# A change to a kernel

A Trainium2 kernel in raw Bass. Each change is traced through the code before it is run; then its result is given, and at the end why.

## The inputs

From the reference program:

~~~python
kernel_name = 'mk_decoder_preln_d1_seqx_r4_39f440'
~~~

The reference program's inputs, by name, type and shape:

~~~text
x: float32 [16, 128, 256]
ctx_1024: float32 [16, 128, 256]
L0_attn_W_qkv: float32 [256, 768]
L0_attn_W_proj: float32 [256, 256]
L0_attn_b_proj: float32 [256]
L0_attn_lambda_q1: float32 [8]
L0_attn_lambda_k1: float32 [8]
L0_attn_lambda_q2: float32 [8]
L0_attn_lambda_k2: float32 [8]
L0_attn_subln_w: float32 [16]
L0_xattn_Wq: float32 [256, 256]
L0_xattn_bq: float32 [256]
L0_xattn_Wk: float32 [256, 256]
L0_xattn_bk: float32 [256]
L0_xattn_Wv: float32 [256, 256]
L0_xattn_bv: float32 [256]
L0_xattn_Wf: float32 [256, 256]
L0_xattn_bf: float32 [256]
L0_ffn_router_w: float32 [256, 16]
L0_ffn_expert_bias: float32 [16]
L0_ffn_shared_w1: float32 [1, 256, 1024]
L0_ffn_shared_w2: float32 [1, 256, 1024]
L0_ffn_shared_w3: float32 [1, 1024, 256]
L0_ffn_routed_w1: float32 [16, 256, 256]
L0_ffn_routed_w2: float32 [16, 256, 256]
L0_ffn_routed_w3: float32 [16, 256, 256]
~~~

## The kernel

This version passes the check below. Parts that the changes do not touch are left out, as marked.

~~~python
from contextlib import ExitStack
import numpy as np
import concourse.bass as bass
from concourse import mybir
ALU = mybir.AluOpType
ACT = mybir.ActivationFunctionType
F32 = mybir.dt.float32
BF16 = mybir.dt.bfloat16
I32 = mybir.dt.int32
U32 = mybir.dt.uint32
AX_X = mybir.AxisListType.X
ds = bass.ds
P = 128
NB, D = 16, 256
T = NB * P
KT = D // P
H, HD = 16, 8
VD = 2 * HD
VP = 32
# ... lines 20 to 25 left out
NE, RH, SH = 16, 256, 1024
NT = (2 * T + NE * (P - 1)) // P
ZT, EL = 4, 4
CB = 4
NC = NB // CB
CT = CB * P
# ... lines 32 to 46 left out
FS = SH // P
# ... lines 48 to 83 left out
        self.eng, self.sem, self.n = eng, sem, 0
# ... lines 85 to 89 left out
def decoder_layer(nc, x, ctx_1024, W_qkv, W_proj, b_proj, lq1, lk1, lq2, lk2, subln_w,
                  Wq, bq, Wk, bk, Wv, bv, Wf, bf, router_w, expert_bias,
                  sw1, sw2, sw3, rw1, rw2, rw3, out, qk_parts, x_slots, y_rows):
    es = ExitStack()
    with es:
        def sem(name):
            return es.enter_context(nc.semaphore(name))
        ps = es.enter_context(nc.psum_tensor("ps", [P, 8, 512], F32))
        arena = es.enter_context(nc.sbuf_tensor("arena", [P, 53200], F32))
        BASE = 16512
        def at(offset, name, shape, dt=F32):
            return nc.alloc_sbuf_tensor_at(name, shape, dt, offset=BASE + offset)
# ... lines 102 to 104 left out
            def put(self, name, shape, dt=F32):
                size = int(np.prod(shape[1:])) * (2 if dt is BF16 else 4)
                tile = at(self.offset, name, shape, dt)
                self.offset += -(-size // 32) * 32
                assert self.offset <= self.end, (name, self.offset, self.end)
                return tile
        X = at(0, "X", [P, NB, D])
        small = Shelf(16384, 20480)
        ident = small.put("ident", [P, P])
# ... lines 114 to 142 left out
        Vp = at(77824, "Vp", [P, 2, CB, H, VP])
# ... lines 144 to 161 left out
        A_T = at(139264, "A_T", [P, KT, D])
        M_T = at(141312, "M_T", [P, KT, D])
        bv_x = at(143360, "bv_x", [P, KT, P])
        Cx = at(144384, "Cx", [P, NB, D])
        Ob = at(160768, "Ob", [P, NB, 2, 4, 2, VD])
        part = [at(o, f"part{i}", [P, 3, 4, CT], BF16) for i, o in enumerate((177152, 160768))]
        rest = at(189440, "rest", [P, 2, CT])
        oT = at(193536, "oT", [P, 2, CB, 2, P])
        Wraw = at(201728, "Wraw", [P, 4, KT, D])
        Wqk_in = at(133120, "Wqk_in", [P, KT, 2 * D])
        zero = at(209920, "zero", [P, D])
        spare = at(210976, "spare", [P, NT, W - D])
        U = at(160768, "U", [P, NB, D])
        kT = at(177152, "kT", [P, NC, KT, CT])
        W3s = at(28672, "W3s", [P, FS, D])
        W1s = at(61440, "W1s", [P, KT, SH])
        W2s = at(69632, "W2s", [P, KT, SH])
        xT3 = [at(o, f"xT3_{c}", [P, KT, CT]) for c, o in enumerate((36864, 40960, 133120, 129024))]
        hTs = at(45056, "hTs", [P, FS, CT])
        sil = at(137216, "sil", [P, 2, CT])
        XN = at(110592, "XN", [P, NB, W])
        fo = [at(o, f"fo{i}", [P, CB, D]) for i, o in enumerate((201728, 144384))]
        pr_ = at(205824, "pr_", [P, CB, P])
# ... lines 185 to 191 stand in the diff
        expert_of = choice.put("expert_of", [1, NT], I32)
        routing = Shelf(193536, 209920)
        sel, eq, first, second, both, slot = (
            routing.put(n, [P, NB, NE]) for n in ("sel", "eq", "first", "second", "both", "slot"))
        before = routing.put("before", [P, NB + 1, NE])
        e_less = routing.put("e_less", [P, NE, NE])
        ended = routing.put("ended", [P, NT, NE])
        ones = routing.put("ones", [P, P])
        earlier = routing.put("earlier", [P, P])
        top = routing.put("top", [P, NB])
        back, tiles, first_tile, end_tile = (
            routing.put(n, [P, NE]) for n in ("back", "tiles", "first_tile", "end_tile"))
        tiles_i = routing.put("tiles_i", [P, NE], I32)
        tile_no = routing.put("tile_no", [P, NT])
        W12 = at(144384, "W12", [P, NE, KT, 2 * RH])
# ... lines 207 to 212 stand in the diff
        yo = at(209920, "yo", [P, 2, D])
        yg = at(144384, "yg", [P, NB, 2, D])
        V = Own(nc.vector, sem("vector_order"))
        G = Own(nc.gpsimd, sem("gpsimd_order"))
        x_in = [sem(f"x_in{c}") for c in range(NC)]
        ctx_in = [sem(f"ctx_in{c}") for c in range(NC)]
        Wqk_loaded, Wv_loaded, later_in = sem("Wqk_loaded"), sem("Wv_loaded"), sem("later_in")
        shared_in, router_in, routed_in = sem("shared_in"), sem("router_in"), sem("routed_in")
        filled, ident_made, identb_made = sem("filled"), sem("ident_made"), sem("identb_made")
        mpart_cleared, k_ones, v_ones = sem("mpart_cleared"), sem("k_ones"), sem("v_ones")
        wqk_put = sem("wqk_put")
        qk_made, firsts, rests, seconds, thirds = (sem(n) for n in ("qk_made", "firsts", "rests", "seconds", "thirds"))
        v_made, vt_put = sem("v_made"), sem("vt_put")
        parts_stored = [sem(f"parts_stored{c}") for c in range(NC)]
        packed = [sem(f"packed{u}") for u in range(UNITS)]
        scored, maxed, chained, parted, m_turned, m_copied = (
            sem(n) for n in ("scored", "maxed", "chained", "parted", "max_turned", "max_copied"))
        m_put = [sem(f"max_put{q}") for q in range(4)]
        s_done, exped, pv_done, o_turned, inverted, weighed, combined = (
            sem(n) for n in ("s_done", "exped", "pv_done", "o_turned", "inverted", "weighed", "combined"))
        lifted, wf_turned, wf_put, a_made, a_put, b_made, b_put, m_made, m_put_ = (
            sem(n) for n in ("lifted", "wf_turned", "wf_put", "a_made", "a_put", "b_made", "b_put", "m_made", "m_put"))
        lam_summed, lam_exped, lam_made, wp_made = (sem(n) for n in ("lam_summed", "lam_exped", "lam_made", "wp_made"))
        o_clipped, o_squared, o_summed, bp_added, o_normed, o_made = (
            sem(n) for n in ("o_clipped", "o_squared", "o_summed", "bp_added", "o_normed", "o_made"))
        ctx_turned, cT_put, keys_made, kT_put, vals_made, u_put = (
            sem(n) for n in ("ctx_turned", "cT_put", "keys_made", "kT_put", "vals_made", "u_put"))
        x_added, ctx_added, s_made, nm_made, p_exped, p_turned, pT_put = (
            sem(n) for n in ("x_added", "ctx_added", "s_made", "nm_made", "p_exped", "p_turned", "pT_put"))
# ... lines 242 to 247 stand in the diff
            sem(n) for n in ("router_consts", "chosen_both", "ranked", "slotted", "experts_known"))
        scattered = [sem(f"scattered{p}") for p in range(2)]
        fetched = [sem(f"fetched{p}") for p in range(2)]
        stored = [sem(f"stored{p}") for p in range(2)]
        r_turned, xt_put, r_raised, r_acted, r_gated, r_flipped, ht_put, r_lowered, y_put = (
            sem(n) for n in ("r_turned", "xt_put", "r_raised", "r_acted", "r_gated", "r_flipped", "ht_put", "r_lowered",
                             "y_put"))
        rows_back = [sem(f"rows_back{c}") for c in range(NC)]
        rows_known, spare_made = sem("rows_known"), sem("spare_made")
        routed_added, out_stored = sem("routed_added"), sem("out_stored")
        LATER = 16 * (3 + 2 + 4 + 16 + 4)
        def rows(t, c):
            return t[:, c * CB:(c + 1) * CB]
        def batch(s):
            return s // CS * CB + s % CB
        def parts_of(q, part_):
            return mpart[:, q, 0:6 * HU].rearrange("p (m i a h) -> p i a m h", m=2, i=3, a=2)[:, part_, :, :, :]
        def attn_of(c):
            return Ob[:, c * CB:(c + 1) * CB, :, :, :, :].rearrange("p b a k i d -> p (b a k i) d")
        def wide(v):
            return v[:, :].unsqueeze(1).to_broadcast([P, NB, NE])
        def per_token(v):
            return v.unsqueeze(2).to_broadcast([P, NB, NE])
# ... lines 271 to 278 left out
        def tensor_program():
            t = nc.tensor
            def turn(N, n, bank, tile):
                for j in range(CB):
                    t.wait_ge(N.normed, CB * n + j + 1)
                    for k in range(KT):
                        lo = (j % 2 * KT + k) * P
                        r = t.transpose(ps[:, bank + j // 2, lo:lo + P], tile[:, j, k * P:(k + 1) * P], ident[:, :])
# ... lines 287 to 298 left out
            def values(c, i):
# ... lines 300 to 309 left out
                r.then_inc(v_made, 1)
            def scores(s, a):
# ... lines 312 to 319 left out
                for h in range(4):
                    for m in range(2):
                        rr = slice(MG * m, MG * m + KQ)
                        r = t.matmul(ps[:, b + m, h * P:(h + 1) * P], Qp[u][rr, 4 * a + h, lo:lo + P],
                                     Kp[u][rr, 4 * a + h, lo:lo + P], start=True, stop=True, tile_position=(MG * m, 0))
# ... lines 325 to 330 left out
            def exps(s, a):
# ... lines 332 to 338 left out
                for h in range(4):
                    for m in range(2):
                        rr = slice(MG * m, MG * m + KM)
                        r = t.matmul(ps[:, 2 + m, h * P:(h + 1) * P], Kp[u][rr, 4 * a + h, lo:lo + P],
                                     Qp[u][rr, 4 * a + h, lo:lo + P], start=True, stop=True, tile_position=(MG * m, 0))
                r.then_inc(s_done, 1)
            def pv(s, a):
# ... lines 346 to 351 left out
                for h in range(4):
                    r = t.matmul(ps[VP * h:VP * (h + 1), 4, a * 2 * P:(a + 1) * 2 * P],
                                 Vp[:, s // CS % 2, s % CB, s // CB % 2 * HU + 4 * a + h, :],
                                 prob[:, n:n + 2, h * P:(h + 1) * P],
                                 start=True, stop=True, tile_position=(0, VP * h))
                r.then_inc(pv_done, 1)
            def turn_wf():
                t.wait_ge(later_in, LATER)
                t.wait_ge(vt_put, 2 * 2 + 1)
                for e in range(KT):
                    for k in range(KT):
                        r = t.transpose(ps[:, 6, k * D + e * P:k * D + (e + 1) * P],
                                        Wraw[:, 3, e, k * P:(k + 1) * P], ident[:, :])
# ... lines 365 to 389 left out
            def turn_context(c, bank):
# ... lines 391 to 400 left out
                for j in range(CB):
                    for k in range(KT):
                        lo = (j % 2 * KT + k) * P
                        r = t.transpose(ps[:, bank + j // 2, lo:lo + P], Cx[:, c * CB + j, k * P:(k + 1) * P], ident[:, :])
# ... lines 405 to 426 left out
            def project_o(c, i, bank):
# ... lines 428 to 434 left out
                if c == 3:
                    t.wait_ge(logits_put, 1)
# ... lines 437 to 467 left out
                    if (s, a) in places:
                        i = places.index((s, a))
                        project_values(c, i, 6 + i)
                for c, places in OUT_AT.items():
                    if (s, a) in places:
                        i = places.index((s, a))
                        project_o(c, i, 6 + i)
                for c in range(INSIDE):
                    if (s, a) == ROWS_AT[c]:
                        if c == 0:
                            t.wait_ge(cT_put, 2 * 3)
                        if c == 1:
                            t.wait_ge(kT_put, KT * NC)
                        turn(norm, NC + c, 6, xn)
                    if (s, a) == SCORES_AT[c]:
                        cross_scores(c)
                    if (s, a) == TURN_P_AT[c]:
                        if c == 0:
                            t.wait_ge(kT_put, KT * 3)
                        turn_p(c)
                    if (s, a) == WEIGH_AT[c]:
                        weigh_values(c)
            def route_logits(c):
# ... lines 491 to 501 stand in the diff
                    t.wait_ge(norm3.put, 2 * (c + 1))
                for i, w in enumerate((W1s, W2s)):
                    if n:
                        t.wait_ge((silued, gated)[i], n)
                    for k in range(KT):
                        r = t.matmul(ps[:, i, :], w[:, k, f * P:(f + 1) * P], xT3[c][:, k, :],
                                     start=(k == 0), stop=(k == KT - 1))
                    r.then_inc((gates_in, ups_made)[i], 1)
            def down(c, j):
                n = CB * c + j
                if j == 0:
                    t.wait_ge(gated, FS * (c + 1))
                if n >= 2:
                    t.wait_ge(shared_added, n - 1)
                for f in range(FS):
                    r = t.matmul(ps[:, 2 + j % 2, 0:D], hTs[:, f, j * P:(j + 1) * P], W3s[:, f, :],
                                 start=(f == 0), stop=(f == FS - 1))
                r.then_inc(down_made, 1)
            def cross_scores(c):
                t.wait_ge(norm.put, 2 * (NC + c + 1))
                t.wait_ge(kT_put, 2 * (c + 1))
                for j in range(CB):
                    for k in range(KT):
# ... lines 525 to 527 left out
            def turn_p(c):
                t.wait_ge(p_exped, c + 1)
                for j in range(CB):
                    r = t.transpose(ps[:, 7, j * P:(j + 1) * P], pr_[:, j, :], ident[:, :])
# ... lines 532 to 540 left out
            def turn_x(n):
# ... lines 542 to 545 left out
                for k in range(KT):
                    r = t.transpose(ps[:, p, k * P:(k + 1) * P], xg[:, p, k * P:(k + 1) * P], ident[:, :])
                r.then_inc(r_turned, 1)
            def raise_(n):
                p = n % 2
                e = t.value_load(expert_of[0:1, n:n + 1], min_val=0, max_val=NE - 1)
# ... lines 552 to 558 left out
            def flip(n):
# ... lines 560 to 563 left out
                for k in range(KT):
                    r = t.transpose(ps[:, 4 + p, k * P:(k + 1) * P], sa[:, p, k * P:(k + 1) * P], ident[:, :])
                r.then_inc(r_flipped, 1)
            def lower(n):
                p = n % 2
                e = t.value_load(expert_of[0:1, n:n + 1], min_val=0, max_val=NE - 1)
# ... lines 570 to 577 left out
            for _ in range(WARM):
                t.transpose(ps[:, 0, 0:P], ident[:, :], ident[:, :])
# ... lines 580 to 598 left out
                if s + LEAD < STEPS:
                    scores(s + LEAD, 0)
                if s:
                    pv(s - 1, 1)
                between(s, 0)
                exps(s, 1)
                if s + LEAD < STEPS:
                    scores(s + LEAD, 1)
                pv(s, 0)
                if s + LEAD - 1 < STEPS:
                    turn_max(s + LEAD - 1)
                between(s, 1)
            pv(STEPS - 1, 1)
            t.wait_ge(o_turned, STEPS)
            t.wait_ge(router_in, 32)
            t.wait_ge(shared_in, 48)
            t.wait_ge(exped, 2 * STEPS)
            t.wait_ge(maxed, 2 * STEPS)
            turn(norm3, 0, 4, rows(XN, 0))
            up(0, 0)
            t.wait_ge(norm3.put, 2)
            turn(norm, NC + 2, 4, xn)
            t.wait_ge(x_added, 2 * (NC - 1))
# ... lines 622 to 627 stand in the diff
                project_values(NC - 1, i, 2 + i)
            for i in range(2):
                project_o(NC - 1, i, 4 + i)
            up(0, 3)
            weigh_values(2)
            t.wait_ge(x_added, 2 * NC)
            turn(norm3, 1, 4, rows(XN, 1))
            up(0, 4)
            t.wait_ge(norm3.put, 4)
            turn(norm, NC + 3, 4, xn)
            t.wait_ge(fo_put, CB * 3)
            up(0, 5)
# ... lines 640 to 645 stand in the diff
            turn(norm3, 2, 4, rows(XN, 2))
            t.wait_ge(u_put, 2 * NC)
# ... lines 648 to 654 stand in the diff
            t.wait_ge(logits_put, NC - 1)
# ... lines 656 to 662 stand in the diff
            t.matmul(ps[:, 6, 0:NB * NE], earlier[:, :], flat(both), start=True, stop=False)
            t.matmul(ps[:, 6, 0:NB * NE], ones[:, :], before[:, 0:NB, :].rearrange("p b e -> p (b e)"),
                     start=False, stop=True)
            t.matmul(ps[:, 7, 0:NE], ones[:, :], before[:, NB, :], start=True, stop=True).then_inc(ranked, 1)
            for f in (6, 7):
                up(1, f)
            for j in range(CB):
                down(1, j)
            for f in range(FS):
                up(2, f)
            for j in range(CB):
                down(2, j)
            t.wait_ge(experts_known, 1)
            t.wait_ge(slotted, 1)
            t.wait_ge(routed_in, 16 * 3 * (NE // EL))
            t.wait_ge(shared_added, CB * (NC - 1))
            turn_x(0)
            turn_x(1)
            raise_(0)
            turn_x(2)
            raise_(1)
            flip(0)
            for n in range(NT - 1):
# ... lines 686 to 693 left out
            for f in range(FS):
                up(NC - 1, f)
            for j in range(CB):
                down(NC - 1, j)
        def vector_program():
# ... lines 699 to 829 left out
                        sum_o(c)
                    if (s, a) in ROOT_AT[c]:
                        root_o(ROOT_AT[c].index((s, a)))
                    if (s, a) == NORM_AT[c]:
                        norm_o(c)
                    if (s, a) == OT_AT[c]:
                        turn_attn(c)
                    if (s, a) == ADD_AT[c]:
                        add_o(c, 6)
                for c in range(INSIDE):
                    if (s, a) == STATS_AT[c]:
                        v.wait_ge(x_added, 2 * (c + 1))
                        stats(norm, NC + c, c)
                    if (s, a) == NORMAL_AT[c]:
                        normalize(norm, NC + c, c, xn)
                    if (s, a) == MAX_AT[c]:
                        max_cross(c)
                    if (s, a) == FO_AT[c]:
                        put_fo(c)
            def max_cross(c):
                v.wait_ge(s_made, c + 1)
                V.mark(v.tensor_reduce(nm[:, :], ps[:, 6, :].rearrange("p (j t) -> p j t", j=CB), AX_X, ALU.max, negate=True))
                V.settle()
# ... lines 853 to 860 stand in the diff
                    v.wait_ge(ctx_added, CB)
                V.mark(v.reciprocal(den[:, :], den[:, :]))
                V.settle()
                for j in range(CB):
                    v.wait_ge(f_made, 2 * c + j // 2 + 1)
                    v.scalar_tensor_tensor(fo[c % 2][:, j, :], ps[:, 6 + j // 2, j % 2 * D:(j % 2 + 1) * D], den[:, j:j + 1],
                                           bf_b[:, :], ALU.mult, ALU.add).then_inc(fo_put, 1)
            def add_cross(c):
                v.wait_ge(ctx_added, CB * (c + 1))
                for i in range(2):
                    v.wait_ge(gelued, 2 * c + i + 1)
                    xi = X[:, c * CB + 2 * i:c * CB + 2 * i + 2, :]
                    v.tensor_tensor(xi, xi, fo[c % 2][:, 2 * i:2 * i + 2, :], ALU.add).then_inc(x_done, 1)
            def gate_up(c, f):
                n = FS * c + f
                v.wait_ge(silued, n + 1)
                v.wait_ge(ups_made, n + 1)
                if c and f == 0:
                    v.wait_ge(down_made, CB * c)
                v.tensor_tensor(hTs[:, f, :], sil[:, f % 2, :], ps[:, 1, :], ALU.mult).then_inc(gated, 1)
            def add_shared(c, j):
                v.wait_ge(down_made, CB * c + j + 1)
                xj = X[:, c * CB + j, :]
                v.tensor_tensor(xj, ps[:, 2 + j % 2, 0:D], xj, ALU.add).then_inc(shared_added, 1)
            def choose(chosen):
                step(v.tensor_reduce(top[:, :], sel[:, :, :], AX_X, ALU.max))
                step(v.tensor_tensor(eq[:, :, :], sel[:, :, :], per_token(top[:, :]), ALU.is_equal))
                step(v.tensor_tensor(eq[:, :, :], eq[:, :, :], wide(back), ALU.mult))
                step(v.tensor_reduce(top[:, :], eq[:, :, :], AX_X, ALU.max))
                step(v.tensor_tensor(chosen[:, :, :], eq[:, :, :], per_token(top[:, :]), ALU.is_equal))
            def route():
                v.wait_ge(router_consts, 1)
                v.wait_ge(sigmoided, 1)
# ... lines 894 to 900 stand in the diff
                for b in range(NB):
                    if b == 1:
                        gate_up(1, 4)
                    if b == 9:
                        gate_up(1, 5)
                    r = v.tensor_tensor(before[:, b + 1, :], before[:, b, :], both[:, b, :], ALU.add)
                    if b < NB - 1:
                        step(r)
                r.then_inc(chosen_both, 1)
                v.wait_ge(ranked, 1)
                step(v.tensor_scalar(tiles_i[:, :], ps[:, 7, 0:NE], float(P - 1), None, ALU.add))
                step(v.tensor_scalar(tiles_i[:, :], tiles_i[:, :], 7, None, ALU.logical_shift_right))
                gate_up(1, 6)
                step(v.tensor_copy(tiles[:, :], tiles_i[:, :]))
                step(v.tensor_scalar(e_less[:, :, :], e_less[:, :, :], 0.0, None, ALU.is_gt))
                step(v.tensor_tensor(e_less[:, :, :], e_less[:, :, :], tiles[:, :].unsqueeze(1).to_broadcast([P, NE, NE]),
                                     ALU.mult))
                step(v.tensor_reduce(first_tile[:, :], e_less[:, :, :], AX_X, ALU.add))
                step(v.tensor_tensor(end_tile[:, :], first_tile[:, :], tiles[:, :], ALU.add))
                step(v.tensor_scalar(first_tile[:, :], first_tile[:, :], float(P), None, ALU.mult))
                step(v.tensor_tensor(slot[:, :, :], ps[:, 6, 0:NB * NE].rearrange("p (b e) -> p b e", b=NB),
                                     wide(first_tile), ALU.add))
                gate_up(1, 7)
# ... lines 924 to 930 left out
                for i, chosen in enumerate((first, second)):
                    v.wait_ge(slotted, 1)
                    step(v.tensor_tensor(eq[:, :, :], score[:, :, :], chosen[:, :, :], ALU.mult))
                    step(v.tensor_reduce(gate[:, i, :], eq[:, :, :], AX_X, ALU.add))
                add_shared(1, 0)
                step(v.tensor_tensor(ended[0:1, :, :], end_tile[0:1, :].unsqueeze(1).to_broadcast([1, NT, NE]),
                                     tile_no[0:1, :].unsqueeze(2).to_broadcast([1, NT, NE]), ALU.is_le))
                step(v.tensor_reduce(tile_no[0:1, :], ended[0:1, :, :], AX_X, ALU.add))
                v.tensor_scalar(expert_of[0:1, :], tile_no[0:1, :], float(NE - 1), None, ALU.min).then_inc(experts_known, 1)
# ... lines 940 to 958 left out
            v.tensor_copy(identb[:, :], ident[:, :]).then_inc(identb_made, 1)
# ... lines 960 to 1009 left out
            gate_up(0, 0)
# ... lines 1011 to 1018 left out
            gate_up(0, 1)
            gate_up(0, 2)
# ... lines 1021 to 1024 left out
            gate_up(0, 3)
            normalize(norm, NC + 3, 3, xn)
            put_fo(2)
            gate_up(0, 4)
            add_cross(2)
            v.wait_ge(x_done, 6)
            stats(norm3, 2, 2)
            gate_up(0, 5)
            max_cross(3)
            put_logits(1)
            normalize(norm3, 2, 2, rows(XN, 2))
            gate_up(0, 6)
            gate_up(0, 7)
            add_shared(0, 0)
            put_fo(3)
            put_logits(2)
            add_shared(0, 1)
            add_cross(3)
            v.wait_ge(x_done, 8)
            stats(norm3, 3, 3)
            add_shared(0, 2)
            normalize(norm3, 3, 3, rows(XN, 3))
            add_shared(0, 3)
# ... lines 1048 to 1053 stand in the diff
            for f in range(FS):
                gate_up(2, f)
            for j in range(CB):
                add_shared(2, j)
            v.wait_ge(experts_known, 1)
            gate_routed(0)
            gate_routed(1)
            for n in range(NT):
                if n + 2 < NT:
                    gate_routed(n + 2)
                put_y(n)
            b = 0
            for f in range(FS):
                gate_up(NC - 1, f)
                for _ in range(ROUTED_WITH_UP[f]):
                    if b % CB == 0:
                        v.wait_ge(rows_back[b // CB], 16)
                    if b == 0:
                        v.wait_ge(shared_added, CB * (NC - 1))
                    add_routed(b)
                    b += 1
            for j in range(CB):
                if b < NB:
# ... lines 1077 to 1080 left out
        def scalar_program():
            a = nc.scalar
            def fill(tile, value, made):
                nothing = ident[:, 0:1]
                if len(tile.shape) == 3:
                    nothing = nothing.unsqueeze(2)
                a.activation(tile, nothing.to_broadcast(list(tile.shape)), ACT.Copy, scale=0.0,
                             bias=value).then_inc(made, 1)
            def put_turned(N, n, bank, tile, plus=0.0):
                for i in range(2):
                    a.wait_ge(N.turned, 2 * n + i + 1)
                    a.activation(tile[:, :, 2 * i * P:2 * (i + 1) * P].rearrange("p k (j t) -> p k j t", j=2),
                                 ps[:, bank + i, :].rearrange("p (j k t) -> p k j t", j=2, k=KT),
                                 ACT.Copy, bias=plus).then_inc(N.put, 1)
            def put_first(c, f):
# ... lines 1096 to 1098 left out
                a.activation(part[c == 1][:, 0, f, :], ps[:, qk_bank(c, f), :], ACT.Copy).then_inc(firsts, 1)
            def put_second(c, f):
                a.wait_ge(rests, 4 * c + f + 1)
                a.activation(part[c == 1][:, 1, f, :], rest[:, f % 2, :], ACT.Copy).then_inc(seconds, 1)
            def put_values(c, i):
# ... lines 1104 to 1107 left out
                a.wait_ge(v_made, 2 * c + i + 1)
                a.activation(Vp[:, c % 2, 2 * i:2 * i + 2, :, 0:VD],
                             ps[:, 6 + i, :].rearrange("p (j h d) -> p j h d", j=2, h=H), ACT.Copy).then_inc(vt_put, 1)
            def copy_max(s):
# ... lines 1112 to 1114 left out
                a.activation(mT[:, s % 4, :], ps[:, 5, 0:P // 2].bitcast(BF16), ACT.Copy).then_inc(m_copied, 1)
# ... lines 1116 to 1124 left out
            def put_weights(tile, bank, made, put):
                a.wait_ge(made, 1)
                a.activation(tile[:, :, :], ps[:, bank, :].rearrange("p (k e) -> p k e", k=KT), ACT.Copy).then_inc(put, 1)
            def put_context(c, bank):
                for i in range(2):
                    a.wait_ge(ctx_turned, 2 * c + i + 1)
                    a.activation(cT[c % 2][:, :, 2 * i * P:2 * (i + 1) * P].rearrange("p k (j t) -> p k j t", j=2),
                                 ps[:, bank + i, :].rearrange("p (j k t) -> p k j t", j=2, k=KT), ACT.Copy).then_inc(cT_put, 1)
# ... lines 1133 to 1138 left out
            def put_u(c, i, bank):
                a.wait_ge(vals_made, 2 * c + i + 1)
                a.wait_ge(o_normed, c + 1)
                a.activation(U[:, c * CB + 2 * i:c * CB + 2 * i + 2, :], ps[:, bank, :].rearrange("p (j d) -> p j d", j=2),
                             ACT.Copy).then_inc(u_put, 1)
# ... lines 1144 to 1167 left out
                    if (s, a_) in places:
                        i = places.index((s, a_))
                        put_u(c, i, 6 + i)
                for c in range(NC - 1):
                    if (s, a_) == SQUARE_AT[c]:
                        square_o(c)
                for c in range(INSIDE):
                    if (s, a_) == ROWS_AT[c]:
                        put_turned(norm, NC + c, 6, xT, 1.0)
                    if (s, a_) == EXP_AT[c]:
                        exp_cross(c)
                    if (s, a_) == TURN_P_AT[c]:
                        put_p(c)
            def exp_cross(c):
                a.wait_ge(nm_made, c + 1)
                for j in range(CB):
                    r = a.activation(pr_[:, j, :], ps[:, 6, j * P:(j + 1) * P], ACT.Exp, scale=1.0 / TEMPERATURE,
                                     bias=nm[:, j:j + 1], accum_out=den[:, j:j + 1])
                r.then_inc(p_exped, 1)
            def put_p(c):
                a.wait_ge(p_turned, c + 1)
                a.activation(pT[:, :, :].rearrange("p b t -> p (b t)"), ps[:, 7, :], ACT.Copy).then_inc(pT_put, 1)
            def gelu(c):
# ... lines 1191 to 1196 stand in the diff
                if n >= 2:
                    a.wait_ge(gated, n - 1)
                a.activation(sil[:, f % 2, :], ps[:, 0, :], ACT.Silu).then_inc(silued, 1)
            def put_x(n):
                p = n % 2
                a.wait_ge(r_turned, n + 1)
                if n >= 2:
                    a.wait_ge(r_raised, n - 1)
                a.activation(xt[:, p, :, :].rearrange("p k t -> p (k t)"), ps[:, p, 0:D], ACT.Copy).then_inc(xt_put, 1)
            def act_routed(n):
                p = n % 2
                a.wait_ge(r_raised, n + 1)
                if n >= 2:
                    a.wait_ge(r_flipped, n - 1)
                a.activation(sa[:, p, :], ps[:, 2 + p, 0:RH], ACT.Silu).then_inc(r_acted, 1)
            def put_h(n):
                p = n % 2
                a.wait_ge(r_flipped, n + 1)
                if n >= 2:
                    a.wait_ge(r_lowered, n - 1)
                a.activation(ht[:, p, :, :].rearrange("p k t -> p (k t)"), ps[:, 4 + p, 0:D], ACT.Copy).then_inc(ht_put, 1)
            a.wait_ge(ident_made, 1)
            fill(Kp[0][:, :, :].rearrange("p h t -> p (h t)").bitcast(F32), TWO_ONES, k_ones)
            fill(Vp[:, :, :, :, VD:VP].rearrange("p c b h d -> p (c b h) d"), 1.0, v_ones)
            for u in range(1, UNITS):
                fill(Kp[u][:, :, :].rearrange("p h t -> p (h t)").bitcast(F32), TWO_ONES, k_ones)
            for c in range(PROJECTED):
                put_turned(norm, c, 4, xT_of(c))
                for f in range(4):
                    put_first(c, f)
                if c < 2:
                    for i in range(2):
                        put_values(c, i)
            for s in range(LEAD - 1):
                copy_max(s)
            a.wait_ge(lam_summed, 1)
            a.activation(lw[:, 2:4], lw[:, 0:2], ACT.Exp).then_inc(lam_exped, 1)
            for s in range(STEPS):
                exp(s, 0)
                between(s, 0)
                exp(s, 1)
                if s + LEAD - 1 < STEPS:
                    copy_max(s + LEAD - 1)
                between(s, 1)
            gelu(0)
            square_o(NC - 1)
            gelu(1)
# ... lines 1244 to 1249 stand in the diff
            silu_up(0, 2)
            for i in range(2):
                put_u(NC - 1, i, 2 + i)
            silu_up(0, 3)
            put_turned(norm3, 1, 4, xT3[1])
            gelu(2)
            silu_up(0, 4)
# ... lines 1257 to 1274 stand in the diff
            a.wait_ge(experts_known, 1)
            put_x(0)
            put_x(1)
            act_routed(0)
            put_x(2)
            act_routed(1)
            put_h(0)
            for n in range(NT - 1):
                if n + 3 < NT:
                    put_x(n + 3)
                if n + 2 < NT:
                    act_routed(n + 2)
                put_h(n + 1)
            for f in range(FS):
                silu_up(NC - 1, f)
        def gpsimd_program():
            g = nc.gpsimd
            def scale(N, n):
                g.wait_ge(N.stated, n + 1)
                g.tensor_scalar(N.y[:, :], N.mv[:, :, 1], EPS, None, ALU.add).then_inc(N.eps_added, 1)
                g.wait_ge(N.eps_added, n + 1)
                g.tensor_tensor(N.y[:, :], N.y[:, :], minus_half[:, :], ALU.pow).then_inc(N.scaled, 1)
            def add_bias(b):
# ... lines 1298 to 1341 left out
                g.wait_ge(fetched[p], 16 * (n // 2 + 1))
                g.tensor_copy(goes_to[:, n:n + 1], xg[:, p, D:D + 1]).then_inc(rows_known, 1)
            def put_rows(n):
                p = n % 2
                g.wait_ge(y_put, n + 1)
                g.wait_ge(rows_known, n + 1)
                g.indirect_dma_start(
                    out=y_rows, out_offset=bass.IndirectOffsetOnAxis(ap=goes_to[:, n:n + 1].bitcast(U32), axis=0),
                    in_=yo[:, p, :], in_offset=None).then_inc(stored[p], 16)
            def add_context(b):
                if b % CB == 0:
                    g.wait_ge(norm.normed, CB * NC + b + CB)
                g.tensor_tensor(X[:, b, :], X[:, b, :], Cx[:, b, :], ALU.add).then_inc(ctx_added, 1)
            def between(s):
                if (s - 1, 0) in QK_AT:
                    put_third(3, QK_AT.index((s - 1, 0)))
                for c in range(NC - 1):
                    if s == CLIP_AT[c]:
                        clip_o(c)
                for c in range(INSIDE):
                    if s == SCALE_AT[c]:
                        scale(norm, NC + c)
                    if CONTEXT_AT[c] <= s < CONTEXT_AT[c] + CB:
# ... lines 1365 to 1370 stand in the diff
                            pattern=[[-1, P]], channel_multiplier=1).then_inc(ident_made, 1)
            g.wait_ge(filled, 1)
            scale(norm, 0)
            scale(norm, 1)
            for f in range(4):
                put_third(0, f)
            scale(norm, 2)
            for f in range(4):
                put_third(1, f)
            scale(norm, 3)
            for f in range(4):
                put_third(2, f)
            g.iota(spare[:, :, :], pattern=[[P, NT], [0, W - D]], base=2 * T + 1, channel_multiplier=1,
                   allow_small_or_imprecise_dtypes=True).then_inc(spare_made, 1)
            g.wait_ge(mpart_cleared, 1)
            split_max(0)
            split_max(1)
            g.wait_ge(later_in, LATER)
            for s in range(STEPS):
                if s + LEAD - 1 < STEPS:
                    split_max(s + LEAD - 1)
                if s:
                    combine(s - 1)
                between(s)
            combine(STEPS - 1)
            clip_o(NC - 1)
            scale(norm, NC + 2)
            scale(norm3, 0)
            for j in range(CB):
                add_context(2 * CB + j)
            scale(norm3, 1)
            scale(norm, NC + 3)
            for j in range(CB):
                add_context(3 * CB + j)
            scale(norm3, 2)
            scale(norm3, 3)
            g.iota(back[:, :], pattern=[[-1, NE]], base=NE, channel_multiplier=0, allow_small_or_imprecise_dtypes=True)
            g.iota(e_less[:, :, :], pattern=[[1, NE], [-1, NE]], base=0, channel_multiplier=0,
# ... lines 1409 to 1438 left out
        def sync_program():
# ... lines 1440 to 1508 left out
            for i, w in enumerate((Wq, Wk, Wv, Wf)):
                later(Wraw[:, i, :, :], w.rearrange("(e p) d -> p e d", p=P))
            for i in range(3):
                store_part(0, i)
            fetch(0, range(PIECES))
            for s in range(LEAD - 1):
                fetch(1, range(3 * s, 3 * s + 3))
                put_max(s)
            for s in range(STEPS):
                if s + LEAD - 1 < STEPS:
                    put_max(s + LEAD - 1)
                if s in (0, CB):
                    for i in range(3):
                        store_part(1 + s // CB, i)
                if s == QK_AT[3][0] + 1:
                    store_part(3, 0)
                if s == QK_AT[3][0] + 2:
                    store_part(3, 1)
                    store_part(3, 2)
                if s in (2, 3):
                    fetch(2, range(3 * (s - 2), 3 * (s - 2) + 3))
                if CB <= s and s // CB + UNITS - 1 < STEPS // CB and s % CB:
                    fetch(s // CB + UNITS - 1, range(2 * (s % CB) - 2, 2 * (s % CB)))
# ... lines 1532 to 1538 stand in the diff
                    q.dma_start(W1s[:, :, :], sw1[0].rearrange("(k p) f -> p k f", p=P)).then_inc(shared_in, 16)
                if s == 26:
                    q.dma_start(W2s[:, :, :], sw2[0].rearrange("(k p) f -> p k f", p=P)).then_inc(shared_in, 16)
                if s == 29:
                    q.wait_ge(s_done, CS * 7)
                    q.dma_start(W3s[:, :, :], sw3[0].rearrange("(f p) d -> p f d", p=P)).then_inc(shared_in, 16)
            with nc.allow_non_contiguous_dma(reason="one word of each row"):
                q.wait_ge(spare_made, 1)
                q.dma_start(x_slots[:, D:W].rearrange("(n p) d -> p n d", p=P), spare[:, :, :]).then_inc(zeroed, 16)
            for n in range(0, NT, ZT):
                zero_slots(n)
            q.wait_ge(x_done, 2 * NC)
            q.wait_ge(ctx_added, NB)
            for e in range(0, NE, EL):
                q.dma_start(W3[:, e:e + EL, :, :].rearrange("p e k d -> p (e k) d"),
                            rw3[e:e + EL].rearrange("e (k p) d -> p (e k) d", p=P)).then_inc(routed_in, 16)
            for e in range(0, NE, EL):
                if e == NE - EL:
                    q.wait_ge(experts_known, 1)
                for i, w in enumerate((rw1, rw2)):
                    q.dma_start(W12[:, e:e + EL, :, i * RH:(i + 1) * RH].rearrange("p e k f -> p (e k) f"),
                                w[e:e + EL].rearrange("e (k p) f -> p (e k) f", p=P)).then_inc(routed_in, 16)
            for p in range(2):
# ... lines 1562 to 1602 left out
~~~

## The check

Each version is built for the chip and then run in the instruction-level simulator with its race detector on. The run must end, and the outputs must be finite and agree with the reference within bounds. A version can fail by a data race, a semaphore race, a deadlock, NaN or inf, wrong values, a read of memory that it has not written, or a refusal by the build. The simulator fills memory that was never written with NaN and refuses most reads of bytes that still belong to an earlier tile.

## Change 1, to the kernel above

~~~diff
--- before.py
+++ after.py
@@ -185,7 +185,7 @@
         pT = at(207872, "pT", [P, CB, P])
         choice = Shelf(127104, 129024)
         score = choice.put("score", [P, NB, NE])
-        Wr = choice.put("Wr", [P, KT, NE])
+        Wr = choice.put("Wr", [P, KT, VP])
         eb = choice.put("eb", [P, NE])
         slot_i = choice.put("slot_i", [P, 2, NB], I32)
         gate = choice.put("gate", [P, 2, NB])
@@ -207,6 +207,7 @@
         W3 = at(77824, "W3", [P, NE, KT, D])
         xg = at(141312, "xg", [P, 2, W])
         goes_to = at(143392, "goes_to", [P, NT], I32)
+        by_expert = at(143584, "by_expert", [P, P])
         xt = at(22528, "xt", [P, 2, KT, P])
         sa = at(24576, "sa", [P, 2, RH])
         ht = at(26624, "ht", [P, 2, KT, P])
@@ -242,6 +243,7 @@
         f_made, fo_put, gelued, x_done = (sem(n) for n in ("f_made", "fo_put", "gelued", "x_done"))
         zeroed = sem("x_slots_zeroed")
         logits_made, logits_put, sigmoided = sem("logits_made"), sem("logits_put"), sem("sigmoided")
+        router_cleared, logits_raised, by_expert_put = sem("router_cleared"), sem("logits_raised"), sem("by_expert_put")
         gates_in, ups_made, silued, gated, down_made, shared_added = (
             sem(n) for n in ("gates_in", "ups_made", "silued", "gated", "down_made", "shared_added"))
         router_consts, chosen_both, ranked, slotted, experts_known = (
@@ -491,11 +493,14 @@
                 t.wait_ge(norm3.put, 2 * (c + 1))
                 if c < 2:
                     t.wait_ge(norm.put, 2 * (NC + c + 3))
-                for j in range(CB):
-                    for k in range(KT):
-                        r = t.matmul(ps[:, 4, j * NE:(j + 1) * NE], xT3[c][:, k, j * P:(j + 1) * P], Wr[:, k, :],
-                                     start=(k == 0), stop=(k == KT - 1))
-                r.then_inc(logits_made, 1)
+                for k in range(KT):
+                    for j in range(CB):
+                        r = t.matmul(ps[j * VP:(j + 1) * VP, 4, 0:P], Wr[:, k, :], xT3[c][:, k, j * P:(j + 1) * P],
+                                     start=(k == 0), stop=(k == KT - 1), tile_position=(0, j * VP))
+                r.then_inc(logits_raised, 1)
+            def turn_logits(c):
+                t.wait_ge(by_expert_put, c + 1)
+                t.transpose(ps[:, 4, P:2 * P], by_expert[:, :], ident[:, :]).then_inc(logits_made, 1)
             def up(c, f):
                 n = FS * c + f
                 if f == 0:
@@ -622,6 +627,7 @@
             cross_scores(2)
             route_logits(0)
             up(0, 1)
+            turn_logits(0)
             up(0, 2)
             turn_p(2)
             for i in range(2):
@@ -640,6 +646,7 @@
             cross_scores(3)
             route_logits(1)
             up(0, 6)
+            turn_logits(1)
             turn_p(3)
             up(0, 7)
             t.wait_ge(logits_put, 2)
@@ -648,7 +655,9 @@
             down(0, 0)
             weigh_values(3)
             route_logits(2)
-            for j in range(1, CB):
+            down(0, 1)
+            turn_logits(2)
+            for j in range(2, CB):
                 down(0, j)
             up(1, 0)
             up(1, 1)
@@ -656,7 +665,9 @@
             turn(norm3, NC - 1, 4, rows(XN, NC - 1))
             up(1, 2)
             route_logits(NC - 1)
-            for f in (3, 4, 5):
+            up(1, 3)
+            turn_logits(NC - 1)
+            for f in (4, 5):
                 up(1, f)
             t.wait_ge(chosen_both, 1)
             t.wait_ge(router_consts, 1)
@@ -853,8 +864,8 @@
                 v.tensor_scalar(nm[:, :], nm[:, :], 1.0 / TEMPERATURE, None, ALU.mult).then_inc(nm_made, 1)
             def put_logits(c):
                 v.wait_ge(logits_made, c + 1)
-                v.tensor_copy(score[:, c * CB:(c + 1) * CB, :].rearrange("p j e -> p (j e)"),
-                              ps[:, 4, 0:CB * NE]).then_inc(logits_put, 1)
+                v.tensor_copy(score[:, c * CB:(c + 1) * CB, :],
+                              ps[:, 4, P:2 * P].rearrange("p (j e) -> p j e", j=CB)[:, :, 0:NE]).then_inc(logits_put, 1)
             def put_fo(c):
                 v.wait_ge(p_exped, c + 1)
                 if c == 1:
@@ -894,7 +905,6 @@
                 step(v.tensor_tensor(sel[:, :, :], score[:, :, :], wide(eb), ALU.add))
                 choose(first)
                 step(v.scalar_tensor_tensor(flat(sel), flat(first), -3.0e38, flat(sel), ALU.mult, ALU.add))
-                gate_up(1, 3)
                 choose(second)
                 step(v.tensor_tensor(both[:, :, :], first[:, :, :], second[:, :, :], ALU.add))
                 step(v.memset(before[:, 0, :], 0.0))
@@ -1048,6 +1058,7 @@
             for f in range(3):
                 gate_up(1, f)
             put_logits(NC - 1)
+            gate_up(1, 3)
             route()
             for j in range(1, CB):
                 add_shared(1, j)
@@ -1191,6 +1202,11 @@
                 a.wait_ge(fo_put, CB * (c + 1))
                 for i in range(2):
                     a.activation(fo[c % 2][:, 2 * i:2 * i + 2, :], fo[c % 2][:, 2 * i:2 * i + 2, :], ACT.Gelu).then_inc(gelued, 1)
+            def put_by_expert(c):
+                a.wait_ge(logits_raised, c + 1)
+                if c:
+                    a.wait_ge(logits_made, c)
+                a.activation(by_expert[:, :], ps[:, 4, 0:P], ACT.Copy).then_inc(by_expert_put, 1)
             def silu_up(c, f):
                 n = FS * c + f
                 a.wait_ge(gates_in, n + 1)
@@ -1244,6 +1260,7 @@
             put_turned(norm3, 0, 4, xT3[0])
             silu_up(0, 0)
             put_turned(norm, NC + 2, 4, xT, 1.0)
+            put_by_expert(0)
             silu_up(0, 1)
             exp_cross(2)
             put_p(2)
@@ -1257,18 +1274,22 @@
             put_turned(norm, NC + 3, 4, xT, 1.0)
             silu_up(0, 5)
             exp_cross(3)
+            put_by_expert(1)
             silu_up(0, 6)
             put_p(3)
             silu_up(0, 7)
             put_turned(norm3, 2, 4, xT3[2])
+            put_by_expert(2)
             gelu(3)
             silu_up(1, 0)
             silu_up(1, 1)
             put_turned(norm3, NC - 1, 4, xT3[NC - 1])
             silu_up(1, 2)
+            put_by_expert(NC - 1)
+            silu_up(1, 3)
             a.wait_ge(logits_put, NC)
             a.activation(score[:, :, :], score[:, :, :], ACT.Sigmoid).then_inc(sigmoided, 1)
-            for f in range(3, FS):
+            for f in range(4, FS):
                 silu_up(1, f)
             for f in range(FS):
                 silu_up(2, f)
@@ -1365,6 +1386,9 @@
                         add_context(c * CB + s - CONTEXT_AT[c])
                 if 2 <= s < 2 + NB:
                     add_bias(s - 2)
+                if s == 22:
+                    g.wait_ge(v_made, 2 * NC)
+                    g.memset(Wr[:, :, :], 0.0).then_inc(router_cleared, 1)
             G.mark(g.memset(ident[:, :], 0.0))
             G.settle()
             g.affine_select(out=ident[:, :], in_=ident[:, :], compare_op=ALU.not_equal, fill=1.0, base=0,
@@ -1532,7 +1556,8 @@
                 if s in (3, 7, 11, 15):
                     fetch_context(s // CB)
                 if s == 23:
-                    q.dma_start(Wr[:, :, :], router_w.rearrange("(k p) e -> p k e", p=P)).then_inc(router_in, 16)
+                    q.wait_ge(router_cleared, 1)
+                    q.dma_start(Wr[:, :, 0:NE], router_w.rearrange("(k p) e -> p k e", p=P)).then_inc(router_in, 16)
                     q.dma_start(eb[:, :], row(expert_bias, NE)).then_inc(router_in, 16)
                 if s == 25:
                     q.wait_ge(s_done, CS * 6)
~~~

### Trace

1. Hunks in order.
- `Wr` grows from [P, KT, 16] to [P, KT, 32].
- `by_expert` is a new 512-byte row at 143584.
- New semaphores: `router_cleared`, `logits_raised`, `by_expert_put`.
- `route_logits` writes bank 4, columns 0:128, in four 32-partition strips. `turn_logits` transposes into bank 4, columns 128:256.
- PE call sites: a `turn_logits` after up(0,1), up(0,6), down(0,1) and up(1,3).
- `put_logits` reads the transposed columns.
- `gate_up(1, 3)` moves from inside `route()` to just before it.
- ACT gains `put_by_expert`, and `silu_up(1, 3)` moves before the sigmoid.
- GpSimd clears `Wr` at s == 22; the sync queue waits for that at s == 23 and loads columns 0:NE.

2. Space. NT = (4096 + 2032) // 128 = 47. The `choice` shelf holds score 1024 + Wr 256 + eb 64 + slot_i 128 + gate 128 + expert_of 192 = 1792 bytes, against 129024 − 127104 = 1920. It fits. `goes_to` ends at 143392 + 188 = 143580, below 143584. `by_expert` ends at 144096, below 144384, where `Cx`, `W12`, `yg` and `fo1` begin.

3. Which other names cover 143584..144096? `bv_x` spans 143360..144384. `M_T` ends at 143360, `sil` at 141312, and `xg` begins at 141312 and must stop before `goes_to` at 143392. The uses of `bv_x` are left out; it stands with the folded weights. If its readers are PE matmuls of the set-up, they precede `route_logits(0)` on PE. The Trainium skill's TensorE page says matmuls complete in program order, so `logits_raised` covers them before ACT writes `by_expert`. No printed line reads `bv_x` later.

4. Operands of the new matmul. Stationary `Wr[:, k, :]` is [128, 32], moving `xT3[c][:, k, ...]` is [128, 128], and the output is [32, 128] at partitions 0, 32, 64, 96 with `tile_position=(0, j * VP)`. Column tile and output start agree, and all rows begin at 0. Does k outermost with four open groups lose a partial sum? For k = 0 each j sets start; the j = 1 start could clear j = 0's bits. The PSUM page of the Trainium skill gives the zero region as bank × written quadrants, and groups in different quadrants of one bank are independent. Each j owns one quadrant, so the k = 1 matmuls add. Different column tiles of one bank may also be written together.

5. Index check. Strip row j·32 + e, column t holds the logit of token t in block j for expert e. ACT copies all 128 rows, all written, since the strips are 32 wide and stationary columns 16..31 are zero. The transpose gives out[t, j·32 + e]. `put_logits` views columns 128:256 as (j, 32) and takes 0:NE, giving score[t, cCB + j, e]. This agrees with the old layout. Both sides are [P, 4, 16], and VectorE may read PSUM.

6. `Wr` contents. The memset covers all 256 bytes, the wait `router_cleared >= 1` precedes the DMA, and PE waits `router_in` at 32 before the tail. Two DMAs still increment it. The zero columns come from the memset that the DMA waited for, so PE sees them ordered as well.

7. Is the memset too early for the previous tenant of 127104? The tiles on the left-out lines 114–161 are not visible. `XN` starts at 110592 and `choice` at 127104, so with W = 258 it ends exactly there. The memset waits for `v_made` at 2·NC = 8, the last `values(3, 1)` on PE, which reads the projection input. PE reads issued earlier are also complete by then. The tenant cannot be proved from the printed lines.

8. Can that wait hang? `Vp[:, 1]` for chunk 3 is used by `pv` at s = 24..31 (if CS = 8), so `values(3)` must run by about s = 23. At s = 22 GpSimd has already issued `split_max(22 + LEAD - 1)` and `combine(21)`, so PE can advance through step 22 and to the first place in step 23. The sync queue at s = 23 has already done its `put_max`. No cycle appears.

9. Chunk 0 in the tail. PE: cross_scores(2), route_logits(0), up(0,1), turn_logits(0), up(0,2). ACT: silu_up(0,0), put_turned, put_by_expert(0), silu_up(0,1). up(0,1) needs gated 1 and silued 1, both from f = 0. Vector's `put_logits(0)` is on a left-out line after or before `gate_up(0, 0)`; a place before it would hang, but that seems unlikely because the score work follows f = 0. up(0,2) needs gated 2, after turn_logits(0) on PE, so a place before gate_up(0,1) also closes. project_o(3) waits `logits_put` 1 before bank 4 is written.

10. Chunk 1. Vector: gate_up(0,5), max_cross(3), put_logits(1), normalize, gate_up(0,6). PE: route_logits(1), up(0,6) needing gated 6, which is gate_up(0,5); then turn_logits(1), then turn_p(3) and up(0,7). ACT: exp_cross(3), needing nm_made 4 from max_cross(3), then put_by_expert(1), needing logits_raised 2 and logits_made 1. All available. PE waits logits_put 2 before turning norm3 chunk 2 into bank 4.

11. Chunk 2. PE: down(0,0), weigh_values(3), route_logits(2), down(0,1), turn_logits(2), down(0,2) needing shared_added 1, down(0,3) needing 2. Vector: add_shared(0,0), put_fo(3), put_logits(2), add_shared(0,1). ACT does put_by_expert(2) before gelu(3). down(0,1) needs no shared_added count (n = 1), so nothing loops. logits_put 3 precedes the next turn in bank 4.

12. Chunk 3. up(1,3), n = 11, needs gated 11, gate_up(1,2), issued before put_logits(3). ACT puts by_expert, then silu_up(1,3), then waits logits_put 4. Vector's gate_up(1,3) needs silued 12, before that ACT wait. up(1,5) needs gated 13, gate_up(1,4) at b == 1, and PE reaches it before `chosen_both`. Every f still has one gate_up and one silu_up: 3 is removed from both old places.

13. Bank conflicts. While ACT reads bank 4, PE writes banks 0, 1 or 3; the transpose into bank 4 waits `by_expert_put`. Vector reads only after `logits_made`. The reuse of `by_expert` waits `logits_made` at c, so the transpose has read it.

14. The printed orderings all close. The riskiest new access is the GpSimd memset of `Wr` over an older tenant, held by `g.wait_ge(v_made, 2 * NC)`. What remains is a possible race there or on `bv_x`, neither shown by a printed line. The forecast is a pass.

Verdict before the run: it passes the check (chance of passing: 77 in 100).

### Result

The version passed the check. It also gave the right result on a Trainium2 chip.

## Why change 1 passed

A near version read memory that it had not written, or went out of bounds:

~~~text
RuntimeError: Attempt to read data for sbuf tensor Wv__93 (id: 51) accessed memory that's potentially conflicting with
  - Wr_131 (line 101, 
~~~

From that version to this one:

~~~diff
--- before.py
+++ after.py
@@ -1387,4 +1387,7 @@
                 if 2 <= s < 2 + NB:
                     add_bias(s - 2)
+                if s == 22:
+                    g.wait_ge(v_made, 2 * NC)
+                    g.memset(Wr[:, :, :], 0.0).then_inc(router_cleared, 1)
             G.mark(g.memset(ident[:, :], 0.0))
             G.settle()
@@ -1402,5 +1405,4 @@
             for f in range(4):
                 put_third(2, f)
-            g.memset(Wr[:, :, :], 0.0).then_inc(router_cleared, 1)
             g.iota(spare[:, :, :], pattern=[[P, NT], [0, W - D]], base=2 * T + 1, channel_multiplier=1,
                    allow_small_or_imprecise_dtypes=True).then_inc(spare_made, 1)
~~~

The place most easily broken is the first write to `Wr`. The `choice` shelf starts at 127104, and the near version's message shows that `Wv_` uses bytes that `Wr` takes over. There, `g.memset(Wr[:, :, :], 0.0)` stood after `put_third(2, f)`, before GpSimd's step loop, with no wait on the readers of `Wv_`. A later read of `Wv_` then met bytes written as `Wr`, and the simulator refused it. The reader is likely the projection in `values(c, i)`, whose body is left out.

Here the memset stands at `s == 22` behind `g.wait_ge(v_made, 2 * NC)`. Each of four chunks increments `v_made` twice, so 8 means that the last value projection is complete. The sync queue then waits for `router_cleared` before loading `Wr[:, :, 0:NE]`. The deciding rule comes from the message and the code: a new tenant may write only after the old one's last read.

The new matmuls also hold. Each of the four groups interleaved in bank 4 owns one 32-partition quadrant, and the PSUM skill page clears written-bits per bank and quadrant. The zeroed columns let ACT and the transpose handle all 128 rows. `by_expert_put` and `logits_made` order the copy, the transpose and the reuse of `by_expert`. The near version on a chip: not run.

The trace in hindsight. The forecast was right. Steps 7 and 14 decided it: the memset over an older tenant was picked out as the riskiest access and tied to `v_made` at 8. The message names that tenant, `Wv_`, which step 7 could not. Step 3 rested on unseen uses of `bv_x`, step 8 on the unprinted place of chunk 3's projection and on `CS` being 8, and step 9 on the left-out place of `put_logits(0)`. The pass settles that none of these fails in the simulator, and the right result on the chip agrees. Steps 4, 5 and 10 to 13 recount correctly, including the bank 4 hand-overs.

To carry over. When a change adds an early clear to a tile placed by hand at a fixed address, find the older tile on those bytes and check that the clear waits for its last reader, then check that this wait cannot hold up the work that must reach that reader.
